# A change to a kernel

A Trainium2 kernel in raw Bass. Each change is traced through the code before it is run; then its result is given, and at the end why.

## The inputs

The reference program's inputs, by name, type and shape:

~~~text
x: float32 [1, 1024, 128]
ctx_1024: float32 [1, 6404, 128]
L0_attn_norm_w: float32 [128]
L0_attn_op_w: float32 [128, 128]
L0_attn_op_b: float32 [128]
L0_attn_f_in_w: float32 [514, 64]
L0_attn_f_conv_w: float32 [384, 4]
L0_attn_f_conv_b: float32 [384]
L0_attn_f_dt_bias: float32 [2]
L0_attn_f_A_log: float32 [2]
L0_attn_f_D: float32 [2]
L0_attn_f_gnorm_w: float32 [128]
L0_attn_f_outp_w: float32 [64, 128]
L0_attn_b_in_w: float32 [514, 64]
L0_attn_b_conv_w: float32 [384, 4]
L0_attn_b_conv_b: float32 [384]
L0_attn_b_dt_bias: float32 [2]
L0_attn_b_A_log: float32 [2]
L0_attn_b_D: float32 [2]
L0_attn_b_gnorm_w: float32 [128]
L0_attn_b_outp_w: float32 [64, 128]
L0_xattn_gamma_media: float32 [128]
L0_xattn_beta_media: float32 [128]
L0_xattn_gamma_lat: float32 [128]
L0_xattn_beta_lat: float32 [128]
L0_xattn_Wq: float32 [128, 1024]
L0_xattn_bq: float32 [1024]
L0_xattn_Wkv: float32 [128, 2048]
L0_xattn_bkv: float32 [2048]
L0_xattn_Wo: float32 [1024, 128]
L0_xattn_bo: float32 [128]
L0_ffn_ln_gamma: float32 [128]
L0_ffn_ln_beta: float32 [128]
L0_ffn_router_w: float32 [128, 8]
L0_ffn_gate_up_w: float32 [8, 128, 1024]
L0_ffn_down_w: float32 [8, 512, 128]
L0_ffn_shared_gate_up_w: float32 [128, 256]
L0_ffn_shared_down_w: float32 [128, 128]
~~~

## The kernel

This version passes the check below. Parts that the changes do not touch are left out, as marked.

~~~python
import numpy as np
from contextlib import ExitStack
import concourse.bass as bass
from concourse import mybir
F32, F16, U32 = mybir.dt.float32, mybir.dt.float16, mybir.dt.uint32
ACT, ALU, AX = mybir.ActivationFunctionType, mybir.AluOpType, mybir.AxisListType
P = 128
D = 128
T = 1024
TC = T // P
CTX = 6404
CC = CTX // P
LEFT = CTX - CC * P
HD = 64
H = 8
E, F, FS = 8, 512, 128
EPS = 1e-5
NCH = 1 + TC + CC
LAT0, CTX0 = 1, 1 + TC
QB = 512
NBLK = H * T // QB
ZS, AS, AHS = 16.0, 64.0, 16.0
SSC = ZS * AS
LIFT = 8 * float(np.log(2))
XS, WS, HS = 16.0, 64.0, 4.0
BS = 64.0
STEPS = [[0, 1], [2, 3], [4, 5], [6, 7], [8]] + [[CTX0 + 2 * i, CTX0 + 2 * i + 1] for i in range(CC // 2)]
NS = len(STEPS)
assert NS % 6 == 0
LOOP0, LOOPN = 7, 3
TAIL = LOOP0 + 6 * LOOPN
KB = 15
KB_LEFT, KB_LAT = 12, 13
NU = KB * 4
UNITS_HEAD = [0, 2, 2, 2, 2, 2, 2]
UNITS_TURN = [3, 3, 3, 3, 2, 2]
RING = 4
UPS, DOWNS = 2, 3
COMB = 7
DOWN0 = 2 + UPS
NPART = 6
HT = TC // 2
ALL_TILES = range(HT)
SLOTS = 15
ROW = 2 * D + 4
AHEAD = 7
def unit_order():
    order, k = [("shared", 0, 0)], AHEAD
    order += [("slots", i, 0) for i in range(AHEAD)] + [("shared", 1, 0)]
# ... lines 50 to 56 stand in the diff
ORDER = unit_order()
NUNITS = len(ORDER)
LAST_UNIT = NUNITS - 1
def at_unit(kind, a, b=0):
    return ORDER.index((kind, a, b))
def small_work():
    work = {}
    def put(step, part, *entry):
        work.setdefault((step, part), []).append(entry)
    for half in range(2):
        p = at_unit("shared", half)
# ... lines 68 to 74 stand in the diff
        p = at_unit("slots", k)
        put(p + 3, 0, "y", k, 0)
        put(p + 5, 1, "comb", k, 0)
    for e in range(E - 1):
        p = at_unit("dense", e, 3)
        for t, (step, part) in enumerate(((3, 1), (4, 1), (5, 0), (5, 1))):
            put(p + step, part, "own", e, t)
    return work
WORK = small_work()
BANKED = [w for at in sorted(WORK) for w in WORK[at] if w[0] != "comb"]
NSMALL = len(BANKED)
COMB_END = at_unit("slots", SLOTS - 1) + 6
def number(kind, a, b=0):
    return BANKED.index((kind, a, b))
BY_DVE = [sum(w[0] != "rows" for w in BANKED[:n + 1]) for n in range(NSMALL)]
def wait_read(eng, s_rows, s_others, n):
    if BANKED[n][0] == "rows":
        eng.wait_ge(s_rows, BANKED[n][1] + 1)
    else:
        eng.wait_ge(s_others, BY_DVE[n])
def work_at(step, part):
    return WORK.get((step, part), [])
def is_latent(chunk):
    return LAT0 <= chunk < CTX0
class Turn:
    def __init__(self, i, k):
        self.i, self.k = i, k
def step_number(j, st):
    return NS * j + 6 * st.i + (LOOP0 + st.k) if isinstance(st, Turn) else NS * j + st
def place_of(st):
    return (LOOP0 + st.k, st.i) if isinstance(st, Turn) else (st, 0)
def early(j, st, n):
    return isinstance(j, int) and j == 0 and isinstance(st, int) and st < n
def after(eng, s, n):
    if not (isinstance(n, int) and n == 0):
        eng.wait_ge(s, n)
def layer(nc, a, out):
    ctx = ExitStack()
    with ctx:
        def sb(name, shape, dt=F32):
            return ctx.enter_context(nc.sbuf_tensor(name, shape, dt))
        sems = {}
        def sem(name):
            sems[name] = ctx.enter_context(nc.semaphore(name))
            return sems[name]
        def carve(arena):
            at = [0]
            def take(shape, dt=F32, p=P):
                n = int(np.prod(shape))
                words = n if dt != F16 else (n + 1) // 2
                v = arena[0:p, at[0]:at[0] + words]
                at[0] += words
                assert at[0] <= arena.shape[1], (at[0], arena.shape)
                if dt != F32:
                    v = v.bitcast(dt)
                if len(shape) > 1:
                    names = "abcde"[:len(shape)]
                    v = v.rearrange(f"p ({' '.join(names)}) -> p {' '.join(names)}",
                                    **{k: s for k, s in zip(names, shape)})
                return v
            return take
        PS = ctx.enter_context(nc.psum_tensor("PS", [P, 8, 512], F32))
        z_arena = sb("z_arena", [P, 4 * NCH * P // 2])
        take = carve(z_arena)
        Zhi, Zlo = take([NCH, P], F16), take([NCH, P], F16)
        ZThi, ZTlo = take([NCH * P], F16), take([NCH * P], F16)
        take = carve(z_arena)
        take([2 * NCH * P], F16)
        xc, Bc, Cc = take([2, T]), take([2, T]), take([2, T])
        zs_f = take([TC, P])
        take = carve(z_arena)
        xfT_1 = take([QB])
        xfhi_1, xflo_1 = take([QB], F16), take([QB], F16)
        hhi, hlo = take([2, 4, QB], F16), take([2, 4, QB], F16)
        shi, slo = take([QB], F16), take([QB], F16)
        gcl, sil, hid = take([RING, QB]), take([RING, QB]), take([RING, QB])
        xf_1 = take([HT, D])
        xt, Cs_3 = take([SLOTS + 1, 2, P], F16), take([3, QB], F16)
        take = carve(z_arena)
        take([2 * NCH * P], F16)
# ... lines 155 to 177 left out
        reach, etf, pack, packu, power = take([SLOTS, E]), take([SLOTS + 1]), take([2]), take([2], U32), take([E])
        zrow, slot_iota = take([P], F16), take([QB], F16)
        xg_sb, Cs_1 = take([SLOTS, ROW], F16), take([QB], F16)
        Cs = [Cs_3[:, 0], Cs_3[:, 1], Cs_3[:, 2], Cs_1]
        xg_f = xg_sb.rearrange('p i n -> p (i n)').bitcast(F32).rearrange('p (i n) -> p i n', i=SLOTS)
        xg_dram = nc.dram_tensor("xg_dram", (SLOTS * P, ROW // 2), F32, kind="Internal").ap()
# ... lines 184 to 229 left out
        acc = sb("acc", [P, TC, D])
# ... lines 231 to 237 left out
        xf, xfT, xfhi, xflo = (xf_0, xf_1), (xfT_0, xfT_1), (xfhi_0, xfhi_1), (xflo_0, xflo_1)
# ... lines 239 to 304 left out
        fin, stored, sq_st = sem("fin"), sem("stored"), sem("sq_st")
# ... lines 306 to 381 left out
        SLOT_PARTS = [range(0, 4), range(4, 10), range(10, SLOTS)]
# ... lines 383 to 403 left out
        def _(sp):
# ... lines 405 to 417 left out
            sp.dma_start(xg_dram.rearrange("(p i) n -> p (i n)", p=P),
                         VO[:].rearrange("p h g n -> p (h g n)")[:, 0:SLOTS * ROW // 2]).then_inc(xg_zero, 16)
# ... lines 420 to 439 left out
            for c in range(TC):
                sp.wait_ge(fin, c + 1)
                sp.dma_start(outr[:, c, :], xf[c // HT][:, c % HT, :]).then_inc(stored, 16)
            sp.wait_ge(stored, 16 * TC)
        @block.gpsimd
        def _(pool):
# ... lines 446 to 498 left out
            g.memset(ctx_sb[:, 0:CC // 2, 0:1], ZS)
            def scale_ctx(c):
                g.tensor_scalar(ctx_sb[:, c, 1:P], ctx_sb[:, c, 1:P], mv[:, c, 0:1], rs[:, 3, c:c + 1],
                                ALU.subtract, ALU.mult).then_inc(z_scaled, 1)
            for c in CT_PARTS[0]:
                scale_ctx(c)
            pool.wait_ge(zc_ready, 2)
            g.memset(ctx_sb[:, CC // 2:CC, 0:1], ZS)
            g.memset(ctxl[:, 0:1], ZS)
            for c in CT_PARTS[1]:
                scale_ctx(c)
            g.tensor_scalar(ctxl[:, 1:P], ctxl[:, 1:P], mv[0:LEFT, CC, 0:1], rs[0:LEFT, 3, CC:CC + 1],
                            ALU.subtract, ALU.mult).then_inc(z_scaled, 1)
            pool.wait_ge(out_evac, TC)
            pool.wait_ge(yg_done, TC)
            g.memset(ZThi[:, 0:P], 0.0)
            g.memset(ZTlo[:, 0:P], 0.0).then_inc(zt_zero, 1)
            def score_matrix_low(h):
                pool.wait_ge(ah_f32, h + 1)
                pool.wait_ge(ah_sb, 2 * h + 1)
                g.tensor_tensor(AHlo[:, h], AH32[:], AHhi[:, h], ALU.subtract).then_inc(ah_lo, 1)
            for h in range(EARLY):
                score_matrix_low(h)
            pool.wait_ge(zl_ready, 1)
            g.tensor_copy(Zhi[:, LAT0:CTX0, :], zl).then_inc(zl_hi, 1)
            pool.wait_ge(z_hi, N_HI)
            pool.wait_ge(zlT_v, 2)
            g.tensor_tensor(Zlo[0:LEFT, 0, :], ctxl[:], Zhi[0:LEFT, 0, :], ALU.subtract).then_inc(z_lo, 1)
            for i, (c0, w) in enumerate(HI_PARTS):
                g.tensor_tensor(Zlo[:, CTX0 + c0:CTX0 + c0 + w, :], ctx_sb[:, c0:c0 + w, :],
                                Zhi[:, CTX0 + c0:CTX0 + c0 + w, :], ALU.subtract).then_inc(z_lo, 1)
                if i == 4:
                    score_matrix_low(EARLY)
            score_matrix_low(EARLY + 1)
            pool.wait_ge(zl_hi, 1)
            g.tensor_tensor(Zlo[:, LAT0:CTX0, :], zl, Zhi[:, LAT0:CTX0, :], ALU.subtract).then_inc(z_lo, 1)
            def residual_rows(tiles):
                for c in tiles:
                    last = g.tensor_scalar(acc[:, c, :], x_sb[:, c, :], mv[:, c, 0:1], rs[:, 3, c:c + 1], ALU.subtract, ALU.mult)
                return last
            for h in range(EARLY + 2, H):
                residual_rows(range(2 * (h - EARLY - 2), 2 * (h - EARLY - 1)))
                score_matrix_low(h)
            residual_rows(range(2 * (H - EARLY - 2), TC)).then_inc(acc_ready, 1)
            pool.wait_ge(acc_ready, 1)
            g.tensor_tensor(acc[:], acc[:], boB[:].unsqueeze(1).to_broadcast([P, TC, D]), ALU.add).then_inc(acc_ready, 1)
            for e in range(E + 1):
                pool.wait_ge(ld_st[e % 2], 32 * (e // 2) + 32)
                pairs = (GUhi[:, e], GUlo[:, e], DNhi[:, e], DNlo[:, e]) if e < E else (SGhi, SGlo, SDhi, SDlo)
                for k, (src, hi, lo) in enumerate(stage_parts(e % 2, pairs)):
                    n_piece = NPART * e + k + 1
                    g.tensor_scalar(src, src, WS, 0.0, ALU.mult, ALU.add).then_inc(w_scaled, 1)
                    pool.wait_ge(w_scaled, n_piece)
                    g.tensor_copy(hi, src).then_inc(w_head, 1)
                    pool.wait_ge(w_head, n_piece)
                    g.tensor_tensor(lo, src, hi, ALU.subtract).then_inc(stage_used, 1)
            pool.wait_ge(ss_ps, 1)
            g.affine_select(out=J32[:], in_=ones[:], compare_op=ALU.is_gt, fill=0.0, base=0,
                            pattern=[[1, P]], channel_multiplier=-1).then_inc(strict_ready, 1)
            pool.wait_ge(o_acc, 2 * (NBLK - 2))
            g.iota(slot_iota, [[1, QB]], base=0, channel_multiplier=0, allow_small_or_imprecise_dtypes=True)
            g.iota(tokid, [[P, HT]], base=0, channel_multiplier=1, allow_small_or_imprecise_dtypes=True)
            for i in range(E):
                g.memset(power[:, i:i + 1], float(E ** i))
            g.memset(etf, 0.0)
            g.memset(zrow, 0.0).then_inc(consts, 1)
            pool.wait_ge(rows_ready, 1)
            pool.wait_ge(xg_zero, 16)
            for k in range(2):
                for t in ALL_TILES:
                    g.indirect_dma_start(xg_dram, bass.IndirectOffsetOnAxis(ap=posu[:, k, t:t + 1], axis=0),
                                         xrow_f[:, k, t, :], None).then_inc(sent, 16)
            def norm_rows(dst, src, t, at):
                return g.tensor_scalar(dst, src, mv[:, t, 0:1], rs[:, 3, at + t:at + t + 1], ALU.subtract, ALU.mult)
            for u in range(LAST_UNIT):
                hi, lo = hidden_parts(u)
                pool.wait_ge(f_hi, u + 1)
                g.tensor_tensor(lo, hid[:, u % RING], hi, ALU.subtract).then_inc(f_lo, 1)
                if 5 <= u < 9:
                    t = u - 5
# ... lines 579 to 589 stand in the diff
            def root(k):
                act.wait_ge(sq_in, k)
                s.activation(rs[:, 1, :], rs[:, 0, :], ACT.Sqrt).then_inc(sq_out, 1)
            root(1)
            act.wait_ge(xs_ready, 1)
            for c in range(0, TC, 2):
                s.activation(xs2[:, c], doubled(x_sb[:, c]), ACT.Copy, scale=rx[:, c:c + 1]).then_inc(xs_a, 1)
            act.wait_ge(nw_ready, 1)
            for q in range(2):
                act.wait_ge(w_ps, q + 1)
                nw = nw64[:, q:q + 1]
                s.activation(Wch[:, q, 0:2].rearrange("p g k c -> p (g k c)"), PS[:, 4 + 2 * q, :], ACT.Copy, scale=nw)
                s.activation(Wch[:, q, 2].rearrange("p k c -> p (k c)"), PS[:, 5 + 2 * q, 0:2 * P], ACT.Copy, scale=nw)
                s.activation(Wzh[0:HD, q], PS[0:HD, 5 + 2 * q, 2 * P:3 * P], ACT.Copy, scale=nw[0:HD])
                s.activation(Wdt[0:HD, q, 0:2], PS[0:HD, 5 + 2 * q, 3 * P:3 * P + 2], ACT.Copy, scale=nw[0:HD]).then_inc(w_hi, 1)
            act.wait_ge(consts, 1)
            for q, b in X_ORDER:
                act.wait_ge(xT_ps, 4 if (q, b) in X_ORDER[0:2] else 8)
                s.copy(xTh[0:HD, q, 3 + b * QB:3 + (b + 1) * QB], PS[0:HD, 2 * q + b, :])
                s.copy(xTh[HD:P, q, 2 + b * QB:2 + (b + 1) * QB], PS[HD:P, 2 * q + b, :]).then_inc(xT_hi, 1)
            act.wait_ge(ld_nd, N_ND)
            s.activation(Aneg[:], Alog[:], ACT.Exp).then_inc(dt_a, 1)
            act.wait_ge(dt_v, 1)
            s.activation(dtc[:, 1], dtc[:, 1], ACT.Exp).then_inc(dt_a, 1)
            act.wait_ge(op_ps, 1)
            s.copy(opT, PS[:, 7, 0:P]).then_inc(op_sb, 1)
            act.wait_ge(op_ps, 3)
            for q in range(2):
                s.activation(Wout[:, q], PS[:, 7, (1 + q) * P:(2 + q) * P], ACT.Copy,
                             scale=V["gw_" + "fb"[q]]).then_inc(op_sb, 1)
            act.wait_ge(dt_v, 2)
            s.activation(dtc[:, 5], dtc[:, 4], ACT.Exp).then_inc(dt_a, 1)
            act.wait_ge(tri_ps, 1)
            s.activation(dcy[:].rearrange("p k q c h -> p (k q c h)"), PS[:, 0, P:P + 12 * TC], ACT.Exp).then_inc(dt_a, 1)
            s.activation(rt[:, 5, 0:1], iota8[:, 0:1], ACT.Silu)
            def silu_conv(n):
                (q, r), half = CONV[n % 8], n // 8
                act.wait_ge(conv_ps, n + 1)
                if r < 3:
                    dst, bias = (xc, Bc, Cc)[r][:, q, half * QB:(half + 1) * QB], cbias[:, q, r:r + 1]
                    s.activation(dst, PS[:, conv_bank(n), :], ACT.Silu, bias=bias, scale=1 / (XS * WS)).then_inc(silu_done, 1)
                else:
                    dst = (zs_f, zs_b)[q][:, 4 * half:4 * half + 4, :].rearrange("p c n -> p (c n)")
                    s.activation(dst, PS[:, conv_bank(n), :], ACT.Silu, scale=1 / (XS * WS)).then_inc(silu_done, 1)
            def high_ctx(i):
                c0, w = HI_PARTS[i]
                act.wait_ge(z_scaled, c0 + w)
                s.copy(Zhi[:, CTX0 + c0:CTX0 + c0 + w, :], ctx_sb[:, c0:c0 + w, :]).then_inc(z_hi, 1)
            def state_rows(c):
                act.wait_ge(xb_ps, c + 1)
                if c >= 2:
                    act.wait_ge(s_ps, c - 1)
                s.copy(Bm[:, c % 2], halves_of(TURNED_XB, 1)).then_inc(bm_done, 1)
            def gate_turned(c):
                act.wait_ge(gt_ps, c + 1)
                after(act, out_ps, c)
                s.copy(ygT, halves_of(GATE)).then_inc(gt_sb, 1)
            def gate_out(c):
                act.wait_ge(out_ps, c + 1)
                if c == 0:
                    act.wait_ge(brow_ready, 3)
                both = yo.rearrange("p q c n -> p (q c) n")[:, c:2 * TC - c:2 * TC - 1 - 2 * c, :]
                s.copy(both, halves_of(GATE, 1)).then_inc(out_evac, 1)
            def chunk_act(c):
                act.wait_ge(ys_ps, c + 1)
                after(act, y2_done, c)
                for q in range(2):
                    for h in range(2):
                        last = s.activation(t1[:, q, h * HD:(h + 1) * HD],
                                            PS[:, FROM_STATE, q * P + h * HD:q * P + (h + 1) * HD], ACT.Copy,
                                            scale=dcy[:, 0, q, c, h:h + 1])
                last.then_inc(t1_done, 1)
                if c:
                    gate_turned(c - 1)
                if c + 2 < TC:
                    state_rows(c + 1)
                if c == 0:
                    for n in range(8, 8 + AHEAD):
                        silu_conv(n)
                if c < 3:
# ... lines 670 to 773 left out
                    weights(j, st)
                    if st == 1 and not first:
                        evac(j - 1)
                if end:
                    for i in range(LOOPN):
                        for k in range(6):
                            weights(j, Turn(i, k))
                            if (i, k) == (0, 0):
                                half_act(0, 0)
                            elif (i, k) == (0, 4):
                                half_act(0, 1)
                else:
                    with act.Fori(0, LOOPN) as i:
                        for k in range(6):
                            weights(j, Turn(i, k))
                for st in range(TAIL, NS):
                    weights(j, st)
                    if st == NS - 2 and nxt:
                        a_high(j + 2)
            a_high(0)
            a_row(0)
            for i in range(KEYS_FIRST, N_KEYS):
                turned_keys(i, ZThi, zt_hi)
            for h in LATE:
                wide_act(h)
                turned_keys(2 * (h - EARLY), ZTlo, zt_lo)
                joint_act(h)
                turned_keys(2 * (h - EARLY) + 1, ZTlo, zt_lo)
            for i in range(2 * len(LATE), N_KEYS):
                turned_keys(i, ZTlo, zt_lo)
            wide_act(H - 1)
            a_high(1)
            a_row(1)
            joint_act(H - 1)
            s.activation(rt[:, 5, 0:1], iota8[:, 0:1], ACT.Exp)
            act.wait_ge(m_row, 1)
            s.copy(row_pair(0)[:, :, 0, :], PS[0:1, 0:2, :]).then_inc(row_hi, 1)
            block_act(0, first=True)
            with act.Fori(1, NBLK - 2) as j:
                block_act(j)
            block_act(NBLK - 2, nxt=False)
            block_act(NBLK - 1, nxt=False, end=True)
            evac(NBLK - 1)
            s.activation(rt[:, 5, 0:1], iota8[:, 0:1], ACT.Silu)
            def silu(u):
                act.wait_ge(f_clip, u + 1)
                if u >= RING:
                    act.wait_ge(f_hid, u + 1 - RING)
                s.activation(sil[:, u % RING], gcl[:, u % RING], ACT.Silu, scale=1 / (XS * WS)).then_inc(f_silu, 1)
            def high(u):
                kind, a, i = ORDER[u]
                act.wait_ge(f_hid, u + 1)
                if (kind, a) == ("shared", 1):
                    act.wait_ge(dn_ps, number("shared", 0, HT - 1) + 1)
                elif kind == "slots" and a >= 4:
                    act.wait_ge(dn_ps, number("y", a - 4) + 1)
                elif kind == "dense" and a >= 2:
                    act.wait_ge(dn_ps, number("own", a - 2, HT - 1) + 1)
                s.copy(hidden_parts(u)[0], hid[:, u % RING]).then_inc(f_hi, 1)
            def weighed_high(k):
                n = number("y", k)
                act.wait_ge(dn_ps, n + 1)
                if k >= 3:
                    act.wait_ge(comb_ps, k - 2)
                s.activation(yw[:, k % 3, 0], PS[:, DOWN0 + n % DOWNS, 0:P], ACT.Copy,
                             scale=xg_f[:, k, D + 1:D + 2]).then_inc(y_hi, 1)
            def rows_turned_act(f):
                n, w = number("rows", f), 2 if 2 * f + 1 < SLOTS else 1
                act.wait_ge(dn_ps, n + 1)
                s.copy(xt[:, 2 * f:2 * f + w],
                       PS[:, DOWN0 + n % DOWNS, 0:2 * w * P].rearrange("p (i k n) -> p i k n", i=w, k=2)).then_inc(xt_sb, 1)
            for u in range(NUNITS):
                silu(u)
                if u:
                    high(u - 1)
                for kind, k, _ in work_at(u, 0):
                    if kind == "y":
                        weighed_high(k)
                for kind, k, _ in work_at(u - 1, 1):
                    if kind == "rows":
# ... lines 854 to 860 stand in the diff
            root(4)
        @block.vector
        def _(dve):
            v = nc.vector
            n = [0]
            def settle(ins):
                n[0] += 1
                ins.then_inc(dve_step, 1)
                dve.wait_ge(dve_step, n[0])
            def inv_root(k, w, var, mul=1.0, add=EPS, twice=False):
                first = v.tensor_scalar(rs[:, 0, 0:w], var, mul, add, ALU.mult, ALU.add)
                if twice:
                    first = v.tensor_scalar(rs[:, 0, w:2 * w], var, 1.0 + EPS, EPS * EPS, ALU.mult, ALU.add)
                    w = 2 * w
                first.then_inc(sq_in, 1)
                dve.wait_ge(sq_in, k)
                dve.wait_ge(sq_out, k)
                settle(v.reciprocal(rs[:, 3, 0:w], rs[:, 1, 0:w]))
                settle(v.tensor_tensor(rs[:, 1, 0:w], rs[:, 3, 0:w], rs[:, 3, 0:w], ALU.mult))
                settle(v.tensor_tensor(rs[:, 1, 0:w], rs[:, 1, 0:w], rs[:, 0, 0:w], ALU.mult))
                settle(v.tensor_scalar(rs[:, 1, 0:w], rs[:, 1, 0:w], -0.5, 1.5, ALU.mult, ALU.add))
                settle(v.tensor_tensor(rs[:, 3, 0:w], rs[:, 3, 0:w], rs[:, 1, 0:w], ALU.mult))
            settle(v.memset(rs[:], 1.0))
            settle(v.memset(mv[:], 1.0))
            dve.wait_ge(ld_x, 16)
            for c in range(TC):
                last = v.bn_stats(stx[:, c, :], x_sb[:, c, :])
            settle(last)
            for c in range(TC):
                last = v.bn_aggr(mvx[:, c, :], stx[:, c, :])
            settle(last)
            settle(v.tensor_tensor(rx[:], mvx[:, :, 0], mvx[:, :, 0], ALU.mult))
            settle(v.tensor_tensor(rx[:], rx[:], mvx[:, :, 1], ALU.add))
            inv_root(1, TC, rx[:])
            v.tensor_scalar(rx[:], rs[:, 3, 0:TC], XS, None, ALU.mult).then_inc(xs_ready, 1)
            dve.wait_ge(xs_ready, 1)
            for c in range(1, TC, 2):
                v.tensor_scalar(xs2[:, c].rearrange("p q r d -> p (q r) d"), doubled(x_sb[:, c]), rx[:, c:c + 1], None,
                                ALU.mult).then_inc(xs_v, 1)
            dve.wait_ge(ld_nw, N_NW)
            for q in range(2):
                last = v.tensor_scalar(nw64[:, q:q + 1], V["nw_" + "fb"[q]], WS, None, ALU.mult)
            last.then_inc(nw_ready, 1)
            dve.wait_ge(nw_ready, 1)
            for q in range(2):
                nw = nw64[:, q:q + 1]
                dve.wait_ge(w_hi, q + 1)
                def low_part(lo, ps, hi, p=P):
                    return v.scalar_tensor_tensor(out=lo, in0=ps, scalar=nw[0:p], in1=hi, op0=ALU.mult, op1=ALU.subtract)
                low_part(Wcl[:, q, 0:2].rearrange("p g k c -> p (g k c)"), PS[:, 4 + 2 * q, :],
                         Wch[:, q, 0:2].rearrange("p g k c -> p (g k c)"))
                low_part(Wcl[:, q, 2].rearrange("p k c -> p (k c)"), PS[:, 5 + 2 * q, 0:2 * P],
                         Wch[:, q, 2].rearrange("p k c -> p (k c)"))
                low_part(Wzl[0:HD, q], PS[0:HD, 5 + 2 * q, 2 * P:3 * P], Wzh[0:HD, q], HD)
                low_part(Wdt[0:HD, q, 2:4], PS[0:HD, 5 + 2 * q, 3 * P:3 * P + 2], Wdt[0:HD, q, 0:2], HD).then_inc(w_sb, 1)
            for k, (q, b) in enumerate(X_ORDER):
                dve.wait_ge(xT_hi, k + 1)
                for p, shift in ((0, 3), (HD, 2)):
                    at = slice(shift + b * QB, shift + (b + 1) * QB)
                    last = v.tensor_tensor(xTl[p:p + HD, q, at], PS[p:p + HD, 2 * q + b, :], xTh[p:p + HD, q, at], ALU.subtract)
                last.then_inc(xT_lo, 1)
            def ctx_stats(lo, hi):
                for c in range(lo, hi):
                    last = v.bn_stats(st6[:, c, :], ctx_sb[:, c, :])
                settle(last)
            MAGIC = float(0x5F3759DF)
            def ctx_root(lo, hi, piece):
                w = hi - lo
                y = ci.bitcast(F32)[:, 0:w]
                if piece == 0:
                    settle(v.tensor_scalar(rs[:, 0, lo:hi], mv[:, lo:hi, 1], EPS, None, ALU.add))
                    settle(v.tensor_scalar(ci[:, 0:w], rs[:, 0, lo:hi].bitcast(U32), 1, None, ALU.logical_shift_right))
                    v.tensor_scalar(cu[:, 0:w], rs[:, 0, lo:hi], -0.5, None, ALU.mult)
                    settle(v.tensor_scalar(ci[:, 0:w], ci[:, 0:w], -1.0, MAGIC, ALU.mult, ALU.add))
                elif piece < 4:
                    settle(v.tensor_tensor(rs[:, 1, lo:hi], y, y, ALU.mult))
                    settle(v.tensor_tensor(rs[:, 1, lo:hi], rs[:, 1, lo:hi], cu[:, 0:w], ALU.mult))
                    settle(v.scalar_tensor_tensor(out=y, in0=rs[:, 1, lo:hi], scalar=1.5, in1=y, op0=ALU.add, op1=ALU.mult))
                else:
                    v.tensor_scalar(rs[:, 3, lo:hi], y, ZS, None, ALU.mult).then_inc(zc_ready, 1)
# ... lines 941 to 1136 left out
            def project_acc(b, k):
# ... lines 1138 to 1141 left out
                for i in range(2):
                    t = b // H * 4 + 2 * k + i
                    last = v.scalar_tensor_tensor(out=acc[:, t, :], in0=o[:, i, 0:D], scalar=rden[:, 2 * k + i:2 * k + i + 1],
                                                  in1=acc[:, t, :], op0=ALU.mult, op1=ALU.add)
                last.then_inc(o_acc, 1)
            MAGIC = float(0x5F3759DF)
            def half_norm(half, piece, twice=True):
# ... lines 1149 to 1151 left out
                if piece == 0:
                    for t, c in enumerate(tiles):
                        last = v.bn_stats(st6[:, t, :], acc[:, c, :])
# ... lines 1155 to 1172 left out
                elif piece < 8:
                    for t in (0, 1) if piece == 6 else (2, 3):
                        last = norm_row(xf[half][:, t, :], acc[:, tiles[t], :], t, HT if twice else 0)
                        if not twice:
                            last.then_inc(fin, 1)
                    if twice:
                        last.then_inc(xf_ready, 1)
                else:
                    for t in (0, 1) if piece == 8 else (2, 3):
                        last = norm_row(acc[:, tiles[t], :], acc[:, tiles[t], :], t)
# ... lines 1183 to 1189 left out
            def route(half, piece):
                m, l = mx8[:, half], lg[:, half]
                wide = lambda x: x.unsqueeze(2).to_broadcast([P, HT, E])
                if piece == 0:
                    for t in range(HT):
                        last = v.max(m[:, t], l[:, t])
                    settle(last)
                elif piece == 1:
                    for t in range(HT):
                        last = v.max_index(ix8[:, half, t], m[:, t], l[:, t])
                    settle(last)
                elif piece == 2:
                    v.tensor_copy(ixf[:, half], ix8[:, half])
                    v.tensor_tensor(ex[:, half].unsqueeze(2), m[:, :, 1:2], m[:, :, 0:1], ALU.subtract).then_inc(rt_v, 1)
                elif piece == 3:
                    dve.wait_ge(rt_a, half + 1)
                    settle(v.tensor_scalar(wts[:, half, 0], ex[:, half], 1.0, HS * WS, ALU.add, ALU.mult))
                    settle(v.reciprocal(wts[:, half, 0], wts[:, half, 0]))
                    settle(v.tensor_tensor(wts[:, half, 1], wts[:, half, 0], ex[:, half], ALU.mult))
                elif piece < 6:
                    k, dst = piece - 4, (cb, cb2)[piece - 4][:, half]
                    settle(v.tensor_tensor(dst, iota8[:].unsqueeze(1).to_broadcast([P, HT, E]),
                                           ixf[:, half, :, k:k + 1].to_broadcast([P, HT, E]), ALU.is_equal))
                    settle(v.tensor_tensor(dst, dst, wide(wts[:, half, k]), ALU.mult))
                else:
                    settle(v.tensor_tensor(cb[:, half], cb[:, half], cb2[:, half], ALU.add))
            def hot(piece):
# ... lines 1217 to 1248 left out
                else:
                    settle(v.tensor_tensor(reach[0:1], incl[0:1].unsqueeze(1).to_broadcast([1, SLOTS, E]),
                                           slot_iota[0:1, 0:SLOTS].unsqueeze(2).to_broadcast([1, SLOTS, E]), ALU.is_le))
                    settle(v.tensor_reduce(etf[0:1, 0:SLOTS].unsqueeze(2), reach[0:1], AX.X, ALU.add))
# ... lines 1253 to 1268 left out
            def half_in_block(st):
# ... lines 1270 to 1283 left out
                elif st == 9:
# ... lines 1285 to 1288 left out
                    route(0, 0)
                elif st == 10:
                    route(0, 1)
                    route(0, 2)
                elif st == 11:
                    hot(0)
                elif st == 12:
                    route(0, 3)
# ... lines 1297 to 1359 left out
                            ALU.add).then_inc(row_sum, 1)
            dve.wait_ge(row_sum, 1)
            settle(v.tensor_copy(rcol_hl[:, 0], rcol[:]))
            v.tensor_tensor(rcol_hl[:, 1], rcol[:], rcol_hl[:, 0], ALU.subtract).then_inc(col_ready, 1)
            dve.wait_ge(m_row, 1)
            v.tensor_copy(row_pair(0)[:, :, 1, :], PS[0:1, 2:4, :]).then_inc(row_lo, 1)
            a_low(1)
            block_dve(0, first=True)
            dve.wait_ge(acc_ready, 2)
            with dve.Fori(1, NBLK - 2) as j:
                block_dve(j)
            block_dve(NBLK - 2, nxt=False)
            block_dve(NBLK - 1, maxes=False, nxt=False, end=True)
            project_acc(NBLK - 1, 0)
            project_acc(NBLK - 1, 1)
            def clip(u):
                dve.wait_ge(f_gate, u + 1)
                if u >= RING:
                    dve.wait_ge(f_silu, u + 1 - RING)
                lim = 10.0 * XS * WS
                v.tensor_scalar(gcl[:, u % RING], PS[:, u % 2], lim, -lim, ALU.min, ALU.max).then_inc(f_clip, 1)
            def hidden(u):
                dve.wait_ge(f_silu, u + 1)
                dve.wait_ge(f_up, u + 1)
                if u >= RING:
                    dve.wait_ge(f_hi, u + 1 - RING)
                    dve.wait_ge(f_lo, u + 1 - RING)
                v.scalar_tensor_tensor(out=hid[:, u % RING], in0=PS[:, 2 + u % UPS], scalar=HS / (XS * WS),
                                       in1=sil[:, u % RING], op0=ALU.mult, op1=ALU.mult).then_inc(f_hid, 1)
            def added(c, bank, share):
                return v.scalar_tensor_tensor(out=acc[:, c, :], in0=PS[:, bank, 0:P], scalar=share,
                                              in1=acc[:, c, :], op0=ALU.mult, op1=ALU.add)
            def small_dve(kind, a, t):
                if kind in ("comb", "rows"):
                    return
                n = number(kind, a, t)
                bank = DOWN0 + n % DOWNS
                dve.wait_ge(dn_ps, n + 1)
                if kind in ("shared", "own"):
                    half = a if kind == "shared" else 1
                    if (kind, a, t) == ("shared", 1, 0):
                        dve.wait_ge(base_rows, HT)
                    if BY_DVE[n] >= 3:
                        dve.wait_ge(dn_acc, BY_DVE[n] - 2)
                    share = 1 / (HS * WS) if kind == "shared" else cb[:, 1, t, a:a + 1]
                    added(HT * half + t, bank, share).then_inc(dn_acc, 1)
                elif kind == "y":
                    if a >= 4:
                        choice(a)
                    dve.wait_ge(y_hi, a + 1)
                    v.scalar_tensor_tensor(out=yw[:, a % 3, 1], in0=PS[:, bank, 0:P], scalar=xg_f[:, a, D + 1:D + 2],
                                           in1=yw[:, a % 3, 0], op0=ALU.mult, op1=ALU.subtract).then_inc(dn_acc, 1)
                elif kind == "turned":
                    turned(1, bank).then_inc(xfT_v, 1)
                    dve.wait_ge(xfT_v, 2)
                    v.memset(ui[:, 0:1], 0.0).then_inc(dn_acc, 1)
                else:
                    v.tensor_copy(lg[:, 1], PS[:, bank, 0:HT * E].rearrange("p (c e) -> p c e", c=HT)).then_inc(rt_read, 1)
                    dve.wait_ge(rt_read, 2)
                    v.memset(ui[:, 0:1], 0.0).then_inc(dn_acc, 1)
            def half_done(piece):
                if piece == 0:
                    dve.wait_ge(base_rows, HT)
                    dve.wait_ge(comb_ps, SLOTS)
                    dve.wait_ge(dn_acc, BY_DVE[number("shared", 0, HT - 1)])
                if piece < 2:
                    for t in (2 * piece, 2 * piece + 1):
                        last = v.tensor_tensor(acc[:, t, :], acc[:, t, :], PS[:, COMB, t * P:(t + 1) * P], ALU.add)
                    last.then_inc(comb_read, 1)
                else:
                    if piece == 2:
                        dve.wait_ge(comb_read, 2)
                    half_norm(0, piece - 2, twice=False)
                    if piece == 7:
                        v.memset(ui[:, 0:1], 0.0).then_inc(roots, 1)
            def side_work(u):
                if u < 4:
                    if u == 0:
                        dve.wait_ge(o_acc, 2 * NBLK)
                    half_norm(1, 2 * u)
# ... lines 1440 to 1449 stand in the diff
                clip(u)
                if u:
                    for kind, a, t in work_at(u - 1, 0) + work_at(u - 1, 1):
                        small_dve(kind, a, t)
                    hidden(u - 1)
                side_work(u)
            hidden(LAST_UNIT)
            dve.wait_ge(f_hi, LAST_UNIT + 1)
            v.tensor_tensor(hlo[:, 1, 3], hid[:, LAST_UNIT % RING], hhi[:, 1, 3], ALU.subtract).then_inc(last_lo, 1)
            for u in range(NUNITS, NUNITS + 6):
                for kind, a, t in work_at(u - 1, 0) + work_at(u - 1, 1):
                    small_dve(kind, a, t)
            dve.wait_ge(dn_acc, BY_DVE[-1])
            for t in ALL_TILES:
                dve.wait_ge(last_ps, t + 1)
                added(HT + t, LAST_BANKS[t], cb[:, 1, t, E - 1:E]).then_inc(dn_acc, 1)
                dve.wait_ge(dn_acc, BY_DVE[-1] + t + 1)
                v.bn_stats(st6[:, t, :], acc[:, HT + t, :]).then_inc(sq_st, 1)
            dve.wait_ge(sq_st, HT)
            dve.wait_ge(fin, HT)
            for t in ALL_TILES:
                last = v.bn_aggr(mv[:, t, :], st6[:, t, :])
            settle(last)
            inv_root(4, HT, mv[:, 0:HT, 1])
            for t in ALL_TILES:
                norm_row(xf[1][:, t, :], acc[:, HT + t, :], t).then_inc(fin, 1)
        @block.tensor
        def _(pe):
            t = nc.tensor
            def mm(o, l, r, start=True, stop=True):
                return t.matmul(o, l, r, start=start, stop=stop)
            pe.wait_ge(consts, 1)
            pe.wait_ge(iwk_ready, 1)
            for q in range(2):
                for r in range(3):
                    for k in range(2):
                        o = (2 * r + k) * P
                        t.transpose(PS[:, 4 + 2 * q + o // 512, o % 512:o % 512 + P],
                                    iwk[:, q, r, 2 * k:2 * k + 2].rearrange("p k d -> p (k d)"), I32[:])
                t.transpose(PS[0:HD, 5 + 2 * q, 2 * P:3 * P], iw[:, q, 0], I32[:])
                t.transpose(PS[0:HD, 5 + 2 * q, 3 * P:3 * P + 2], iwdt[0:2, q], I32[0:2, 0:2]).then_inc(w_ps, 1)
            for c in range(TC):
                pe.wait_ge((xs_a, xs_v)[c % 2], c // 2 + 1)
                for q in range(2):
                    at = place(q, c)
                    last = mm(PS[:, 2 * q + at // 4, at % 4 * P:(at % 4 + 1) * P], xs2[:, c, q].rearrange("p r d -> p (r d)"),
                              (I32, J32)[q][:])
                last.then_inc(xT_ps, 1)
            pe.wait_ge(w_sb, 2)
            for n, (q, b) in enumerate(X_ORDER):
                pe.wait_ge(xT_lo, n + 1)
                for c in range(4 * b, 4 * b + 4):
                    o = PS[:, 0, 2 * (q * TC + c):2 * (q * TC + c) + 2]
                    at = slice(3 + c * P, 3 + (c + 1) * P)
                    mm(o, xTh[0:HD, q, at], Wdt[0:HD, q, 0:2], stop=False)
                    mm(o, xTh[0:HD, q, at], Wdt[0:HD, q, 2:4], start=False, stop=False)
                    last = mm(o, xTl[0:HD, q, at], Wdt[0:HD, q, 0:2], start=False)
            last.then_inc(dt_ps, 1)
            pe.wait_ge(ld_mw, N_MW)
            t.transpose(PS[:, 7, 0:P], opw, I32[:]).then_inc(op_ps, 1)
            def convolve(n):
                (q, r), half = CONV[n % 8], n // 8
                o = PS[:, conv_bank(n), :]
                if n == 7:
                    pe.wait_ge(silu_done, 1)
                elif n in (8, 9):
                    pe.wait_ge(silu_done, 7 if n == 8 else 6)
                elif n == 10:
                    pe.wait_ge(silu_done, 9)
                elif n > 10:
                    pe.wait_ge(silu_done, n)
                if r == 3:
                    for k in range(4):
                        c = 4 * half + k
                        at = slice(3 + c * P, 3 + (c + 1) * P)
                        xh, xl = xTh[0:HD, q, at], xTl[0:HD, q, at]
                        ok = o[:, k * P:(k + 1) * P]
                        mm(ok, xh, Wzh[0:HD, q], stop=False)
                        mm(ok, xh, Wzl[0:HD, q], start=False, stop=False)
                        last = mm(ok, xl, Wzh[0:HD, q], start=False)
# ... lines 1530 to 1771 left out
            def half_turned(half, bank):
                pe.wait_ge(xf_ready, 2 * half + 2)
                for t_ in range(HT):
                    last = t.transpose(PS[:, bank, t_ * P:(t_ + 1) * P], xf[half][:, t_, :], I32[:])
# ... lines 1776 to 1782 left out
            def slots_turned(f, bank):
                tiles = [i for i in (2 * f, 2 * f + 1) if i < SLOTS]
# ... lines 1785 to 1974 left out
            expert = [(packs[k // E] >> (3 * (k % E))) & (E - 1) for k in range(SLOTS)]
# ... lines 1976 to 2023 left out
            def small_pe(kind, a, t_):
                at = slice(t_ * P, (t_ + 1) * P)
                if kind == "comb":
# ... lines 2027 to 2030 left out
                    for t in ALL_TILES:
                        at = slice(t * P, (t + 1) * P)
                        for k in range(2):
                            last = mm(PS[:, COMB, at], Cs[a % 4][:, at], yw[:, a % 3, k], start=False,
                                      stop=(a, t, k) == (SLOTS - 1, HT - 1, 1))
# ... lines 2036 to 2114 left out
~~~

## The check

Each version is built for the chip and then run in the instruction-level simulator with its race detector on. The run must end, and the outputs must be finite and agree with the reference within bounds. A version can fail by a data race, a semaphore race, a deadlock, NaN or inf, wrong values, a read of memory that it has not written, or a refusal by the build. The simulator fills memory that was never written with NaN and refuses most reads of bytes that still belong to an earlier tile.

## Change 1, to the kernel above

~~~diff
--- before.py
+++ after.py
@@ -50,7 +50,7 @@
     for e in range(E):
         for i in range(4):
             order.append(("dense", e, i))
-            if k < SLOTS:
+            if i % 2 == 0 and k < SLOTS:
                 order.append(("slots", k, 0))
                 k += 1
     return order
@@ -68,7 +68,7 @@
         for t in ALL_TILES:
             put(p + 3 + t, 1, "shared", half, t)
     put(5, 1, "turned", 1, 0)
-    put(10, 1, "routed", 1, 0)
+    put(8, 1, "routed", 1, 0)
     for f in range(2, (SLOTS + 1) // 2):
         put(at_unit("slots", 2 * f) - 3, 1, "rows", f, 0)
     for k in range(SLOTS):
@@ -579,11 +579,12 @@
                     if t == 0:
                         pool.wait_ge(xf_ready, 4)
                     norm_rows(acc[:, HT + t, :], acc[:, HT + t, :], t, 0).then_inc(base_rows, 1)
-                t = u - COMB_END - 8
-                if 0 <= t < HT:
-                    if t == 0:
+                t0 = 2 * (u - COMB_END - 8)
+                if 0 <= t0 < HT:
+                    if t0 == 0:
                         pool.wait_ge(roots, 1)
-                    norm_rows(xf[0][:, t, :], acc[:, t, :], t, 0).then_inc(fin, 1)
+                    for t in (t0, t0 + 1):
+                        norm_rows(xf[0][:, t, :], acc[:, t, :], t, 0).then_inc(fin, 1)
         @block.scalar
         def _(act):
             s = nc.scalar
@@ -854,7 +855,7 @@
                         rows_turned_act(k)
                 if u == 6:
                     half_act(1, 0)
-                elif u == 14:
+                elif u == 12:
                     half_act(1, 1)
                     s.activation(rt[:, 5, 0:1], iota8[:, 0:1], ACT.Silu)
             high(LAST_UNIT)
@@ -1440,10 +1441,10 @@
                     half_norm(1, 2 * u + 1)
                 elif u == 7:
                     turned_low(1)
-                elif 11 <= u < 14:
-                    route(1, u - 11)
-                elif 15 <= u < 19:
-                    route(1, u - 12)
+                elif 9 <= u < 12:
+                    route(1, u - 9)
+                elif 13 <= u < 17:
+                    route(1, u - 10)
                 elif 0 <= u - COMB_END < 8:
                     half_done(u - COMB_END)
             for u in range(NUNITS):
~~~

### Trace

1. The diff, hunk by hunk.
   - `unit_order`: a slot unit follows only the dense units with even `i`. This moves every `at_unit` position after 10, and with them `WORK`, `BANKED`, `BY_DVE`, `COMB_END` and the banks `DOWN0 + n % DOWNS`.
   - `routed`: PE work moves from (10,1) to (8,1). It touches `lg[:, 1]`, `rt_read`, `dn_acc`.
   - Pool: two `xf[0]` rows per unit, each with a `fin` increment, after `roots`.
   - ACT: `half_act(1, 1)` moves from u = 14 to 12.
   - DVE: `route(1, 0..2)` moves to u = 9..11, and `route(1, 3..6)` to 13..16.

2. The new order by hand. Unit 0 is shared 0, units 1..7 are slots 0..6, and 8 is shared 1. Then dense(0,0)=9, slot 7=10, dense(0,1)=11, dense(0,2)=12, slot 8=13, dense(0,3)=14. The pattern repeats every six units: slots 9..14 sit at 16, 19, 22, 25, 28, 31. Dense(1,3)=20, (2,3)=26, (3,3)=32. After that only dense units remain: (4,3)=36, (5,3)=40, (6,3)=44, (7,3)=48. Eight even positions (e = 0..3, i = 0 and 2) hold exactly slots 7..14, so none is dropped. `NUNITS` stays 49, and the last unit is still dense(7,3), as `hlo[:, 1, 3]` in the tail needs.

3. Does the half 0 finish still fit? `COMB_END` = 31 + 6 = 37 (it was 30). `half_done(0..7)` runs at u = 37..44, inside `range(NUNITS)`. Pool has u ≤ 47. `t0 = 2 * (u - 45)` gives 0 at u = 45 and 2 at u = 46, then 4, which is outside. Rows 0..3 are all written. One row per unit would have needed u = 48, which this loop lacks; the pairing covers that.

4. Can Pool's `wait_ge(roots, 1)` at u = 45 close a cycle? `roots` is incremented in DVE `side_work(44)`. DVE reaches it after `hidden(43)`, which needs `f_lo` ≥ 40. Pool has already issued the `f_lo` increment for unit 45 before waiting. No cycle among the printed waits.

5. Do the counts of `fin` keep their meaning? Pool supplies four, one per `norm_rows`. DVE executes `dve.wait_ge(fin, HT)` before it overwrites `mv` and before its own four increments. SP waits for c + 1. The first four values can come only from Pool, tiles 0..3 in order. The Pool core rule in the Trainium skill (GPSIMD Engine Reference) about partitions of another core does not bite: each row reads and writes its own partitions, and the two rows of a pair are different tiles.

6. The combination wait. Comb 14 is at (36,1). `half_done(0)` at u = 37 waits `comb_ps` ≥ 15, after DVE has processed y 14, listed at (34,0), in iteration 35. The old gap was the same: slot 14 at 24, comb at 29, `half_done(0)` at 30. It depends on no later DVE work.

7. Numbers in `BANKED`: rows2=0, shared00=1, y0=2, shared01=3, rows3=4, y1=5, shared02=6, turned=7, y2=8, shared03=9, y3=10, y4=11, routed=12, y5=13, y6=14, rows4=15, shared10=16, shared11=17, y7=18, shared12=19, shared13=20, y8=21, rows5=22, own00=23, own01=24, y9=25, own02=26, own03=27. DVE walks `work_at(u-1, 0) + work_at(u-1, 1)`, the same sorted order, so `dn_acc` reaches `BY_DVE[n]` exactly at item n.

8. A new coincidence: (19,0) holds both y9 and own02, and 25 and 31 repeat it. Formerly y steps after slot 7 were odd while own part 0 steps were even. Is the three-bank rotation a deadlock there? With a three-bank reuse, own02 (26) needs item 23, read in DVE iteration 18. Own03 (27) at (19,1) needs item 24 from (18,1), read in DVE iteration 19 after `clip(19)`. Step 5 already has that shape: item 6 at (5,1) needs item 3 from (4,1). Y9 (25) needs rows5 (22), which ACT copies in iteration 17. ACT `weighed_high(9)` then waits for `dn_ps` ≥ 26, and y9 precedes own02 in the list. The printed waits are satisfiable. The PE loop's placement of gate, up and parts is left out, so its reuse wait is not settled here.

9. Operand rings. `yw[:, k % 3]`: y7 at step 13 waits `comb_ps` ≥ 5, that is comb 4 at (10,1). y14 at 34 waits for comb 11 at (27,1). For slots, `high` of slot 8 at unit 13 waits for y4 at (8,0); slot 14 at 31 waits for y10 at (22,0). The wider spacing relaxes both.

10. The dense ring. Dense(2,0)=21 needs own(0,3) at (19,1), and dense(3,0)=27 needs (25,1). Dense(4,0)=33 needs (31,1), where formerly (33,1) was required. Dense(5,0)=37 needs own(3,3) at (37,1), unchanged, with `high(37)` in ACT iteration 38. DVE reads the earlier items in iterations 37 and 38 before `hidden(37)`. This tightest case is not made tighter.

11. Rows. Rows4 sits at (10,1) and ACT copies it in iteration 11, for slot 8 at 13. Rows5, 6 and 7 at 16, 22 and 28 serve slots 10, 12 and 14 at 19, 25 and 31. The odd slots 9, 11 and 13 come after their rows too. `xt_sb` still counts f = 2..7 in order.

12. Is the earlier `routed` early for its inputs? `turned` at (5,1) is read by DVE in iteration 6, ACT runs `half_act(1, 0)` at 6, and DVE runs `turned_low(1)` at 7. Unit 8 is shared 1, a unit of half 1, so half 1's turned rows are wanted at that step already. The operands and wait inside routed's PE branch are left out. Item 12 reuses item 9's bank, read in DVE iteration 7.

13. Routing on DVE. Iteration 9 processes (8,1): the copy to `lg[:, 1]`, then `dve.wait_ge(rt_read, 2)`, then `side_work(9)` calls `route(1, 0)`. `route(1, 2)` at 11 increments `rt_v`; ACT's `half_act(1, 1)` is at 12; `route(1, 3)` at 13 waits `rt_a` ≥ 2. ACT issued `silu(12)` before it, so `hidden(12)` in DVE iteration 13 is not blocked. All moves are by two.

14. Is `cb` ready for own00? `route(1, 6)` settles in `side_work(16)`. Own00 at (17,1) is used in DVE iteration 18, after that settled write. The old times were 18 and 19. Had the routes stayed at 15..18, `cb` would have been unfinished at iteration 18; the shift covers it.

15. Accumulation into `acc[:, HT + t]`. Shared 1 is added for steps 11..14, own 0 from 17. The same tile recurs at least four accumulations apart, and `dve.wait_ge(dn_acc, BY_DVE[n] - 2)` completes every item but the immediately previous one. That covers the same-engine read after write the Trainium skill warns of (VectorE: DVE Perf Modes). The base rows, Pool u = 5..8, are fenced by `base_rows`. The tail still covers own(6) at 47..49, as `range(NUNITS, NUNITS + 6)` reaches 49.

16. Weighing. No printed line yields a fault. The riskiest new access is the earlier read of `cb[:, 1]` by own00, closed by `settle(...)` in `route(1, 6)` at u = 16. The remaining doubt is the omitted PE loop with the doubled part 0 at steps 19, 25 and 31, where a cycle would be a deadlock. The forecast is a pass.

Verdict before the run: it passes the check (chance of passing: 85 in 100).

### Result

The version passed the check.

## Why change 1 passed

A near version deadlocked:

~~~text
DeadlockException: Deadlock detected!
simulate(): machine quiescent with 11 timeline(s) still parked — deadlock:
  Core 0: DVE waits for an instruction of its own.
  The program has branches, so an instruction said to be still to come may never run.
  Core 0: DVE is stuck at I-4647 (BNStatsAggregate, kernel.py:1471): fin (Sem250) is 2 and must be >= 4. DVE I-4665 (TensorScalarPtr, kernel.py:1076) would add 1, but comes 11 instructions after this wait, on the same engine; 3 more instructions would add to it.
[cut]
~~~

From that version to this one:

~~~diff
--- before.py
+++ after.py
@@ -51,5 +51,5 @@
         for i in range(4):
             order.append(("dense", e, i))
-            if i % 2 and k < SLOTS:
+            if i % 2 == 0 and k < SLOTS:
                 order.append(("slots", k, 0))
                 k += 1
@@ -580,9 +580,10 @@
                         pool.wait_ge(xf_ready, 4)
                     norm_rows(acc[:, HT + t, :], acc[:, HT + t, :], t, 0).then_inc(base_rows, 1)
-                t = u - COMB_END - 8
-                if 0 <= t < HT:
-                    if t == 0:
+                t0 = 2 * (u - COMB_END - 8)
+                if 0 <= t0 < HT:
+                    if t0 == 0:
                         pool.wait_ge(roots, 1)
-                    norm_rows(xf[0][:, t, :], acc[:, t, :], t, 0).then_inc(fin, 1)
+                    for t in (t0, t0 + 1):
+                        norm_rows(xf[0][:, t, :], acc[:, t, :], t, 0).then_inc(fin, 1)
         @block.scalar
         def _(act):
~~~

The schedule could most easily have broken at Pool's rows of half 0. Pool's loop is `for u in range(LAST_UNIT)`, so u ends at 47, and the rows start only at `COMB_END + 8`. DVE waits `dve.wait_ge(fin, HT)`, that is 4, and its own four `fin` increments come after that wait.

The near version put a slot after each odd `i`: slot 7 at 11, slot 14 at 32, `COMB_END` 38. With `t = u - COMB_END - 8`, one row per unit, only u = 46 and 47 qualify, so tiles 2 and 3 are never normalised. The message says exactly this: DVE is stuck at `BNStatsAggregate`, "fin (Sem250) is 2 and must be >= 4", and the other increments come later on DVE itself.

This version has slot 14 at 31 and `COMB_END` 37. `t0 = 2 * (u - COMB_END - 8)` gives 0 at u = 45 and 2 at u = 46, and `for t in (t0, t0 + 1)` supplies four increments. Even placement alone would reach 3, at u = 45, 46 and 47; pairing alone would reach 4, at u = 46 and 47 (both not run). The pairing is thus what keeps it right. The deciding rule is a count in the code, confirmed by the message.

On a chip. No chip run of this version is shown, and a pass in the simulator leaves that open.

The trace in hindsight. The forecast was right. Step 3 decided it: it named the missing u = 48 and the pairing that covers it; step 5 showed that the first four `fin` values must be Pool's.

Step 1 is false in "moves every `at_unit` position after 10": dense(0,1) stays at 11, and everything from dense(3,3) = 32 on is unchanged.

Step 8 is false in "own part 0 steps were even": formerly they were 20 and 28 for e = 0 and 1, then 33, 37, 41, 45 and 49. No y met the odd ones, since y14 stood at 27.

Steps 8 and 12 left the omitted PE loop and the routed branch open; the pass settles both for the simulator. Step 16 ranked `cb[:, 1]` as riskiest, though the near version broke at `fin`.

To carry over. When a reordering delays the point from which a fixed-length loop starts its last job, count the trips left and compare the increments they give with the wait that needs them, leaving out increments that the waiting engine issues only afterwards.
